# A change to a kernel

A Trainium2 kernel in raw Bass. Each change is traced through the code before it is run; then its result is given, and at the end why.

## The inputs

From the reference program:

~~~python
kernel_name = 'mk_prb_d1_jaxref_r8_197b30'
_drawn_inputs = setup_inputs
def setup_inputs(seed: int=0):
    np.random.seed(seed)
    _w = jnp.asarray
    def _L0_attn_setup():
        import jax, jax.numpy as jnp
        import numpy as np
        import math
        HIDDEN = 128
        HEADS = 16
        HEAD_DIM = HIDDEN // HEADS
        key = jax.random.key(seed)
        ks = jax.random.split(key, 7)
        B, S = (2, 256)
        scale = 1.0 / math.sqrt(HIDDEN)
        return {'x': jax.random.normal(ks[0], (B, S, HIDDEN), dtype=jnp.float32), 'Wq': jax.random.normal(ks[1], (HIDDEN, HIDDEN), dtype=jnp.float32) * scale, 'Wk': jax.random.normal(ks[2], (HIDDEN, HIDDEN), dtype=jnp.float32) * scale, 'Wv': jax.random.normal(ks[3], (HIDDEN, HIDDEN), dtype=jnp.float32) * scale, 'Wo': jax.random.normal(ks[4], (HIDDEN, HIDDEN), dtype=jnp.float32) * scale, 'quantum_phase': jax.random.normal(ks[5], (HEADS, HEAD_DIM), dtype=jnp.float32), 'quantum_amplitude': jnp.ones((HEADS, HEAD_DIM), dtype=jnp.float32)}
    _L0_attn_in = _L0_attn_setup()
    def _L0_ffn_setup():
        import jax, jax.numpy as jnp
        import numpy as np
        TOP_K = 2
        key = jax.random.key(seed)
        k1, k2, k3, k4 = jax.random.split(key, 4)
        B, S, H, F, E = (2, 256, 128, 352, 8)
        hidden_states = jax.random.normal(k1, (B, S, H), dtype=jnp.float32)
        wqkv = jax.random.normal(k2, (3 * E, H), dtype=jnp.float32) * 0.02
        w1 = jax.random.normal(k3, (E, 2 * F, H), dtype=jnp.float32) * 0.02
        w2 = jax.random.normal(k4, (E, H, F), dtype=jnp.float32) * 0.02
        return {'hidden_states': hidden_states, 'wqkv': wqkv, 'w1': w1, 'w2': w2}
    _L0_ffn_in = _L0_ffn_setup()
    _d = {'L0_attn_x': _L0_attn_in['x'], 'L0_attn_Wq': _L0_attn_in['Wq'], 'L0_attn_Wk': _L0_attn_in['Wk'], 'L0_attn_Wv': _L0_attn_in['Wv'], 'L0_attn_Wo': _L0_attn_in['Wo'], 'L0_attn_quantum_phase': _L0_attn_in['quantum_phase'], 'L0_attn_quantum_amplitude': _L0_attn_in['quantum_amplitude'], 'L0_ffn_wqkv': _L0_ffn_in['wqkv'], 'L0_ffn_w1': _L0_ffn_in['w1'], 'L0_ffn_w2': _L0_ffn_in['w2']}
    _x0 = _d['L0_attn_x']
    _d['L0_attn_x'] = jax.random.normal(jax.random.fold_in(jax.random.key(seed), 1), (1, 2048, 128), dtype=_x0.dtype)
    del _x0
    return _d
def setup_inputs(seed=0):
    import zlib
    import numpy as np
    out = dict(_drawn_inputs(seed))
    spreads = {'L0_attn_quantum_amplitude': (1.0, 0.6)}
    factors = {'L0_attn_Wq': 3.564,
     'L0_attn_Wk': 3.18,
     'L0_attn_quantum_phase': 3.175,
     'L0_ffn_wqkv': 8.0,
     'L0_ffn_w1': 8.0,
     'L0_ffn_w2': 8.0}
    for name, (base, spread) in spreads.items():
        noise = np.random.default_rng([zlib.crc32(name.encode()), seed]).standard_normal(out[name].shape)
        drawn = base * np.exp(spread * noise) if base else spread * noise
        out[name] = jnp.asarray(drawn.astype(out[name].dtype))
    for name, factor in factors.items():
        out[name] = (out[name] * factor).astype(out[name].dtype)
    return out
~~~

## The kernel

This version passes the check below. Parts that the changes do not touch are left out, as marked.

~~~python
from contextlib import ExitStack
import numpy as np
import concourse.bass as bass
from concourse import mybir
F32 = mybir.dt.float32
BF16 = mybir.dt.bfloat16
F16 = mybir.dt.float16
ALU = mybir.AluOpType
ACT = mybir.ActivationFunctionType
AX = mybir.AxisListType.X
P = 128
S = 2048
DM = 128
H = 16
D = 8
E = 8
F = 352
NT = S // P
CW = 512
NC = S // CW
# ... lines 21 to 26 left out
FP = NF * P
WITH_PLACE = DM + 4
ROWS = 2 * D
KQ = 1 + 3 * ROWS
HALF = S // 2
LARGE_GROUP, SMALL_GROUP = 3, 2
RING = LARGE_GROUP + SMALL_GROUP
PROBS = 3 * RING
PER_HEAD = NT * NC
SCORE_TILES = H * PER_HEAD
QUADS = PER_HEAD // NC
HALVES = 2
HW = CW // HALVES
SCORE_GROUPS = 2 * (SCORE_TILES // RING) + -(-(SCORE_TILES % RING) // LARGE_GROUP)
ROUNDS = -(-SCORE_TILES // RING)
SIDE_BANK = 5
FIRST_BANKS = (4, SIDE_BANK)
O_BANKS = (6, 7)
EXACT = 2
PLAIN = H - EXACT
JOBS = EXACT * NT * 2
FIRST_JOB_HEAD = 4
JOBS_A_HEAD = 8
JOB_QUAD = 4
PAIR_EXP_AT = 0
# ... lines 52 to 64 stand in the diff
ADD_AT = 12
ISQ8 = float(1.0 / np.sqrt(D))
TWO_PI = 2.0 * np.pi
PI_A = 6.28125
PI_B = float(np.float32(2.0 ** -20 * np.floor((TWO_PI - PI_A) * 2.0 ** 20)))
PI_C = float(TWO_PI - PI_A - PI_B)
ROUND = 12582912.0
# ... lines 72 to 78 stand in the diff
ROOT_STEPS = 2
LEAST = float(np.exp(-62.0))
MOST = 1e33
ONES = 3
STAGES = 4
OPERAND = 64.0
SHIFT_STEP = 2048.0
TO_SHIFT = OPERAND * OPERAND / SHIFT_STEP
ABOVE = 30.0 / ISQ8 * TO_SHIFT
def build(nc, x, Wq, Wk, Wv, Wo, phase, amp, wqkv, w1, w2, ident_in, desc_in, cs_in, sel_in, tri_in, below_in, count_in, heads_in, earlier_in, of_head_in, places_in, out):
    scratch = nc.dram_tensor("qk_parts", [2, H, 2, ROWS, S], F16, kind="Internal").ap()
    shift_rows = nc.dram_tensor("shift_rows", [H, S], F16, kind="Internal").ap()
    kept_x = nc.dram_tensor("kept_x", [P, S], F32, kind="Internal").ap()
    whole = nc.dram_tensor("whole_qk", [2, H, ROWS, S], F32, kind="Internal").ap()
    slots_x = nc.dram_tensor("slots_x", [GROUPS * GROUP * P, WITH_PLACE], F32, kind="Internal").ap()
    results = nc.dram_tensor("results", [2 * S + TILES * P, DM], F32, kind="Internal").ap()
    tiles_x = slots_x.rearrange("(n p) d -> p n d", p=P)
    results_v = results[0:2 * S, :].rearrange("(t p r) d -> p t r d", p=P, r=2)
    x_v = x.rearrange("a (t p) d -> p (a t) d", p=P)
    out_v = out.rearrange("a (t p) d -> p (a t) d", p=P)
    with ExitStack() as ctx:
        def sb(name, shape, dt):
            return ctx.enter_context(nc.sbuf_tensor(name, shape, dt))
        def sem(name):
            return ctx.enter_context(nc.semaphore(name))
        acc = sb("acc", [P, NT, DM], F32)
        xnT = sb("xnT", [P, S + 1], F32)
        big = sb("big", [P, 4, S], F32)
        whole_rotated = [big[:, i, :] for i in range(4)]
        probs = big[:].rearrange("p a n -> p (a n)").rearrange("p (a n) -> p a n", n=CW)
        store = sb("store", [P, 10 * S], F16)
        parts = store[:, 0:8 * S].rearrange("p (a b n) -> p a b n", a=4, b=2)
        attn = xnT[:, 0:S].rearrange("p (t d) -> p t d", d=DM)
# ... lines 112 to 114 left out
        staged = parts_f32[:, 0:STAGES * (2 * F + FP)].rearrange("p (a n) -> p a n", a=STAGES)
        w1_of = [staged[:, i, 0:2 * F] for i in range(STAGES)]
        w2_of = [staged[:, i, 2 * F:2 * F + FP].rearrange("p (f h) -> p f h", h=DM) for i in range(STAGES)]
        whole_x = parts_f32[:, 0:S]
        paired_x = parts_f32[:, 4 * S:5 * S]
        cs = sb("cs", [P, S], F32)
        hidT = cs[:, 0:2 * FP].rearrange("p (a f s) -> p a f s", a=2, f=NF)
        turned_gate = cs[:, 2 * FP:4 * FP].rearrange("p (a n) -> p a n", a=2)
        xg = cs[:, 4 * FP:4 * FP + 4 * DM].rearrange("p (a d) -> p a d", a=4)
# ... lines 124 to 148 left out
        wmat = sb("wmat", [P, 4, DM], F32)
# ... lines 150 to 158 left out
        mod_up = sb("mod_up", [P, 2], F32)
# ... lines 160 to 171 left out
        before = sb("before", [P, E, E], F32)
# ... lines 173 to 183 left out
        rotated = whole_rotated[0:2] + [second[:, i, :] for i in range(2)]
        squares = [big[:, 2 + i, 0:S // 2].bitcast(BF16) for i in range(2)]
        squares += [rotated[i][:, 0:S // 2].bitcast(BF16) for i in range(2, 4)]
# ... lines 187 to 196 left out
        osb = sb("osb", [P, CW], F32)
        osbT = sb("osbT", [P, CW], F32)
# ... lines 199 to 208 left out
        ps = ctx.enter_context(nc.psum_tensor("ps", [P, 8, CW], F32))
# ... lines 210 to 217 left out
        chosen_ready, rank_ps, slot_ready, owner_ready, zeros_ready, rows_ready, zeros_wr, scattered = (
            sem(n) for n in ("chosen_ready", "rank_ps", "slot_ready", "owner_ready", "zeros_ready", "rows_ready", "zeros_wr", "scattered"))
        norm_parts, kmean_ready = sem("norm_parts"), sem("kmean_ready")
        proj_ps, rot_ready, v_ps, v_ready, ones_ready = (sem(n) for n in ("proj_ps", "rot_ready", "v_ps", "v_ready", "ones_ready"))
# ... lines 222 to 236 left out
        staged_ld = [sem(f"staged_ld{i}") for i in range(STAGES)]
# ... lines 238 to 242 left out
        o_copied, o_turned, rden_ready, attn_ready = (sem(n) for n in ("o_copied", "o_turned", "rden_ready", "attn_ready"))
# ... lines 244 to 254 left out
        def first_of(g):
            return min(RING * (g // 2) + LARGE_GROUP * (g % 2), SCORE_TILES)
        def group_tiles(g):
            return range(first_of(g), first_of(g + 1))
        def bank_of(n):
            return n % RING
        def prob_of(n):
            return n % PROBS
        def tile_at(n):
            p, r = n // PER_HEAD, n % PER_HEAD
            s = r % 8
            return p, r // 8, s if s < NC else s - NC ^ 1, r % 2
        def tiles_of_quad(q):
            return range(NC * q, NC * q + NC)
        def groups_for(n):
            whole, rest = divmod(n, RING)
            return 2 * whole + -(-rest // LARGE_GROUP)
        def quads_for(n):
            return (n - 1) // NC + 1
        def job_in(half, k):
            r, i = k // NT, k % NT
            return r, i, half
        def near_keys(ap, i):
            first = (i - 2 + i % 2) // 2 % 4
            blocks = ap.rearrange("p (a n) -> p a n", n=2 * P)
            return blocks[:, 0::3, :] if first == 3 else blocks[:, first:first + 2, :]
        def jobs_before(p):
            return min(max(p - FIRST_JOB_HEAD, 0) * JOBS_A_HEAD, JOBS)
        def expert_step(r):
            m, step = divmod(r - EXPERTS_AT, ROUNDS_A_TILE)
            return (m, step) if 0 <= m <= TILES and step < 3 else (None, None)
        def result_round(m):
            return EXPERTS_AT + ROUNDS_A_TILE * (m + 1)
        def rounds():
            done, j, taken = 0, 0, [0, 0]
            for r in range(ROUNDS + 1):
                w = done // HALVES
                jobs, p = [], w // QUADS
                wanted = jobs_before(p + 1) - j if w % QUADS >= JOB_QUAD else 0
                half = (RING * r + 1) % 2
                for _ in range(min(wanted, 2 if wanted > (QUADS - w % QUADS) * NC // RING else 1)):
                    if taken[half] == JOBS // 2:
                        half = 1 - half
                    jobs.append((p, j, *job_in(half, taken[half])))
# ... lines 299 to 305 stand in the diff
        def quads_in(pieces):
            return [u // HALVES for u in pieces if u % HALVES == HALVES - 1]
        def groups_of_round(r):
            return range(2 * r, min(2 * r + 2, SCORE_GROUPS))
        def load_operands(eng, h, q, k, half, loaded):
            def one(ap):
                return ap.rearrange("o a r n -> (o a r) n")
            at = 64 * half
            cols = slice(HALF * half, HALF * half + HALF)
            eng.dma_start(q[at + 1:at + 1 + ROWS, :], one(scratch[0, bass.ds(h, 1), 0:1, :, :])).then_inc(loaded, 16)
            eng.dma_start(q[at + 1 + ROWS:at + KQ, :], one(scratch[0, bass.ds(h, 1), :, :, :])).then_inc(loaded, 16)
            eng.dma_start(k[at + 1:at + 1 + 2 * ROWS, :], one(scratch[1, bass.ds(h, 1), :, :, cols])).then_inc(loaded, 16)
            eng.dma_start(k[at + 1 + 2 * ROWS:at + KQ, :], one(scratch[1, bass.ds(h, 1), 0:1, :, cols])).then_inc(loaded, 16)
        def run_again(eng):
            eng.wait_ge(again_ready, 1)
            return eng.If(eng.value_load(again[0:1, 0:1], min_val=0, max_val=H * S) != 0)
        @block.sync
        def _(sp):
            for i in range(4):
                sp.dma_start(acc[:, 4 * i:4 * i + 4, :], x_v[:, 4 * i:4 * i + 4, :]).then_inc(x_in[i], 16)
            sp.dma_start(ident[:], ident_in).then_inc(ident_ld, 16)
            sp.dma_start(desc[:], desc_in).then_inc(const_ld, 16)
            sp.dma_start(sel[:], sel_in).then_inc(const_ld, 16)
            sp.dma_start(wqkv_sb[:], wqkv).then_inc(const_ld, 16)
            for i, w in enumerate((Wq, Wk, Wv, Wo)):
                sp.dma_start(wmat[:, i, :], w).then_inc(wmat_ld, 16)
            for dst, src in ((of_head, of_head_in), (heads, heads_in), (earlier, earlier_in)):
                sp.dma_start(dst[:], src).then_inc(head_ld, 16)
            sp.dma_start(cs[:], cs_in).then_inc(cs_ld, 16)
# ... lines 335 to 380 left out
            def stage_weights(m):
                if m == 0:
                    sp.wait_ge(owner_ready, 1)
                    sp.wait_ge(scratch_wr, 8 * 16)
                    sp.wait_ge(norm_parts, 4)
                    sp.wait_ge(v_ready, 4)
                after(sp, y_ready, m - STAGES + 1)
                e = sp.value_load(expert_of[0:1, m:m + 1], min_val=0, max_val=E - 1)
                k = m % STAGES
                sp.dma_start(w1_of[k], w1[bass.ds(e, 1), :, :].rearrange("o p f -> (o p) f")).then_inc(staged_ld[k], 16)
                sp.dma_start(w2_of[k], w2[bass.ds(e, 1), :, :, :].rearrange("o p f h -> (o p) f h")).then_inc(staged_ld[k], 16)
# ... lines 392 to 398 left out
            store_part(1, 1)
            store_shifts(0)
            sp.wait_ge(scratch_wr, 4 * 16)
            sp.wait_ge(rows_ready, 1)
            sp.wait_ge(order_ready, 1)
            h = sp.value_load(head_order[0:1, 0:1], min_val=0, max_val=H - 1)
            load_operands(sp, h, qa[0], ka[:, 0, :], 0, aug_ld[0])
            sp.wait_ge(shift_wr, 16)
            for half in range(2):
                load_shift(0, h, half)
            load_head(1)
            sp.wait_ge(wrap_ready, 1)
            sp.wait_ge(xt_ready, NC)
            sp.dma_start(kept_x, xnT[:, 0:S]).then_inc(x_kept, 16)
            for r, _, _ in rounds():
                m, step = expert_step(r)
                for p in range(2, PLAIN):
                    issued = groups_for(PER_HEAD * (p - 1))
                    if r == -(-issued // 2):
                        sp.wait_ge(score_ready, issued)
                        load_head(p)
                if r - 1 in PARTS_AT:
                    for part in range(2):
# ... lines 422 to 432 stand in the diff
                    sp.wait_ge(order_ready, 2)
                    for i in range(EXACT):
                        h = sp.value_load(head_order[0:1, PLAIN + i:PLAIN + i + 1], min_val=0, max_val=H - 1)
                        for half in range(2):
                            load_operands(sp, h, qe[:, i, :], ka[:, 2 + i, :], half, exact_ld)
                if step == 1 and m + STAGES - 1 < TILES:
                    stage_weights(m + STAGES - 1)
                if step == 1 and m % 2 == 1 and m // 2 + 2 < ROW_PAIRS:
                    load_rows(m // 2 + 2)
                if r == EXACT_AT:
                    load_exact_shifts()
            load_results()
            def attend_whole():
                sp.wait_ge(attn_ready, H)
                sp.dma_start(cs[:], cs_in).then_inc(whole_cs, 16)
                sp.wait_ge(fin_ready, 4)
                sp.dma_start(whole_x, kept_x).then_inc(whole_x_ld, 16)
                sp.wait_ge(w_rot, 16)
                for i in range(4):
                    g, which = i // 2, i % 2
                    for half in range(2):
                        sp.dma_start(whole[which, 8 * g:8 * g + 8, 8 * half:8 * half + 8, :].rearrange("h r n -> r h n"),
                                     whole_rotated[i][64 * half:64 * half + 64, :]).then_inc(whole_wr, 16)
# ... lines 456 to 470 left out
        def _(pool):
# ... lines 472 to 477 left out
            nc.gpsimd.tensor_tensor(squared_w[:], wmat[:, 0:2, :], wmat[:, 0:2, :], ALU.mult).then_inc(squared_ready, 1)
            for c in range(NC):
                if c < NC - 1:
# ... lines 481 to 483 left out
                nc.gpsimd.tensor_tensor(paired_x[:, CW * c:CW * c + CW], xnT[:, CW * c:CW * c + CW], xnT[:, CW * c + 1:CW * c + CW + 1],
# ... lines 485 to 503 left out
            pool.wait_ge(slot_ready, 1)
# ... lines 505 to 509 left out
            result_at = {RING * result_round(m) // NC + 1: m for m in range(TILES)}
            for w in range(SCATTER_AT, H * QUADS):
                i = w - SCATTER_AT
                if i < 2 * NT:
                    pool.wait_ge(pv_done, w * HALVES)
# ... lines 515 to 518 left out
                if w % QUADS == 0 and w // QUADS + 1 < H:
                    pool.wait_ge(pv_done, w * HALVES)
                    head_values(w // QUADS + 1)
# ... lines 522 to 524 left out
        def _(act):
# ... lines 526 to 533 left out
            for c in range(NC):
                act.wait_ge(xt_ps, c + 1)
                nc.scalar.copy(xnT[:, CW * c:CW * c + CW], ps[:, c % 2, :]).then_inc(xt_ready, 1)
            act.wait_ge(xt_ready, 1)
            nc.scalar.copy(xnT[:, S:S + 1], xnT[:, 0:1]).then_inc(wrap_ready, 1)
# ... lines 539 to 544 left out
            def high_part(i):
                act.wait_ge(rot_ready, 4 * (i + 1))
                nc.scalar.copy(parts[:, i, 0, :], rotated[i]).then_inc(hi_ready, 1)
# ... lines 548 to 571 left out
            def gate_of(m):
                act.wait_ge(a_ready, m + 1)
                after(act, hidT_ready, m - 1)
                nc.scalar.activation(turned_gate[:, m % 2, :], ps[:, SIDE_BANK, 0:FP], ACT.Tanh, scale=0.5).then_inc(gate_ready, 1)
            def weights(g):
                tiles = group_tiles(g)
                act.wait_ge(score_ready, g + 1)
                if tiles[-1] >= PROBS:
                    act.wait_ge(pv_done, quads_for(tiles[-1] - PROBS + 1) * HALVES)
# ... lines 581 to 583 left out
            def project(r):
                for q in range(4):
                    act.wait_ge(at_ps, 4 * r + q + 1)
                    nc.scalar.copy(attnT[:, 0:S].rearrange("p (c b j) -> p b c j", c=NC, j=32)[:, 4 * q:4 * q + 4, :, :],
                                   ps[:, q, :].rearrange("p (b c j) -> p b c j", b=4, c=NC)).then_inc(at_ready, 1)
# ... lines 589 to 601 left out
            with run_again(act):
                with act.Fori(0, H) as h:
                    for t in range(NT):
                        act.wait_ge(w_score, h * NT + (t + 1))
                        nc.scalar.activation(probs[:, 0:NC, :], ps[:, 0:NC, :], ACT.Exp, scale=ISQ8).then_inc(w_exp, 1)
                project(1)
        @block.vector
        def _(dve):
            chain = [0]
            def then(ins):
                chain[0] += 1
                ins.then_inc(dve_step, 1)
                dve.wait_ge(dve_step, chain[0])
            for t in range(NT):
                if t % 4 == 0:
                    dve.wait_ge(x_in[t // 4], 16)
                ins = nc.vector.bn_stats(stats[:, t, :], acc[:, t, :])
            then(ins)
            for t in range(NT):
                ins = nc.vector.bn_aggr(mv[:, t, :], stats[:, t, :])
            then(ins)
# ... lines 623 to 631 left out
            then(nc.vector.reciprocal(rstd[:], ve[:, 1, :]))
            then(nc.vector.tensor_tensor(ve[:, 2, :], rstd[:], rstd[:], ALU.mult))
            then(nc.vector.tensor_tensor(ve[:, 3, :], ve[:, 2, :], ve[:, 0, :], ALU.mult))
            then(nc.vector.tensor_scalar(ve[:, 2, :], ve[:, 3, :], -0.5, 1.5, ALU.mult, ALU.add))
            then(nc.vector.tensor_tensor(rstd[:], rstd[:], ve[:, 2, :], ALU.mult))
            for t in range(NT):
                nc.vector.tensor_scalar(xn[:, t, :], acc[:, t, :], mv[:, t, 0:1], rstd[:, t:t + 1],
                                        ALU.subtract, ALU.mult).then_inc(xn_ready, 1)
            dve.wait_ge(sin_ready, 1)
            then(nc.vector.tensor_tensor(ang[:, 6, :], ang[:, 5, :], ang[:, 5, :], ALU.mult))
            then(nc.vector.tensor_scalar(ang[:, 7, :], ang[:, 6, :], -2.0, 1.0, ALU.mult, ALU.add))
            then(nc.vector.tensor_tensor(mod[:], ang[:, 7, :], ang[:, 1, :], ALU.mult))
            then(nc.vector.tensor_scalar(mod_up[:], mod[:, 0:2], OPERAND, None, ALU.mult))
            dve.wait_ge(wmat_ld, 4 * 16)
            nc.vector.tensor_scalar(wo_mod[:], wmat[:, 3, :], mod[:, 2:3], float(1.0 / np.sqrt(2.0)), ALU.mult, ALU.mult).then_inc(wo_ready, 1)
            dve.wait_ge(cs_ld, 16)
            def rest(i):
                if i >= 2:
                    nc.vector.tensor_copy(parts[:, i, 0, :], rotated[i]).then_inc(hi_ready, 1)
                dve.wait_ge(hi_ready, i + 1)
                nc.vector.tensor_tensor(parts[:, i, 1, :], rotated[i], parts[:, i, 0, :], ALU.subtract).then_inc(parts_ready, 1)
            def rotate(n):
                i, c = n // NC, n % NC
# ... lines 655 to 660 stand in the diff
                                                    accum_out=square_sum[:, i:i + 1]))
                nc.vector.tensor_copy(square_kept[:, i - 2:i - 1], square_sum[:, i:i + 1]).then_inc(norm_parts, 1)
            def other_of_second():
                of_square = mean_square[:, :, HALF_HEADS:H]
                x, root, step, twice = (roots[:, i, :, :] for i in range(4))
                then(nc.vector.tensor_scalar(x, of_square, SPREAD * SPREAD, None, ALU.mult))
                then(nc.vector.tensor_scalar(root_bits, x_bits, 1, None, ALU.logical_shift_right))
                then(nc.vector.tensor_scalar(root_bits, root_bits, -1.0, ROOT_GUESS, ALU.mult, ALU.add))
                for _ in range(ROOT_STEPS):
                    then(nc.vector.tensor_tensor(step, root, root, ALU.mult))
                    then(nc.vector.tensor_tensor(twice, step, x, ALU.mult))
                    then(nc.vector.tensor_scalar(step, twice, -0.5, 1.5, ALU.mult, ALU.add))
                    then(nc.vector.tensor_tensor(root, root, step, ALU.mult))
                nc.vector.tensor_tensor(other[:, HALF_HEADS:H, :].rearrange("p h t -> p t h"), x, root, ALU.mult).then_inc(other_ready, 1)
            def key_weights(g):
                dve.wait_ge(const_ld, 3 * 16)
                dve.wait_ge(norm_parts, 2 * g + 2)
                nc.vector.tensor_scalar(sel16[:, g, :], sel[:], (square_sum[:, 1:2], square_kept[:, 1:2])[g], 1.0 / S,
                                        ALU.mult, ALU.mult).then_inc(kmean_ready, 1)
            def mean_squares(g):
                heads_of = slice(HALF_HEADS * g, HALF_HEADS * g + HALF_HEADS)
                dve.wait_ge(square_ps, g + 1)
                nc.vector.tensor_copy(mean_square[:, :, heads_of],
                                      ps[:, FIRST_BANKS[g], 0:NT * HALF_HEADS].rearrange("p (t h) -> p t h", t=NT)).then_inc(square_ready, 1)
            def shifts(g):
                dve.wait_ge(other_ps, g + 1)
                nc.vector.tensor_scalar(shift[:, g, :], ps[:, SIDE_BANK, P:2 * P], -TO_SHIFT, None, ALU.mult).then_inc(shift_ready, 1)
            def reach_of_heads():
# ... lines 689 to 693 left out
                then(nc.vector.tensor_scalar(reach[:, 0:1], ps[:, SIDE_BANK, 0:1], reach[:, 1:2], None, ALU.mult))
                nc.vector.tensor_tensor(reach[:, 2:3], reach[:, 0:1], ps[:, SIDE_BANK, 1:2], ALU.mult).then_inc(reach_ready, 1)
            def take_reach():
                dve.wait_ge(reach_ps, 1)
                then(nc.vector.tensor_copy(rank[:, 0, :], ps[0:1, SIDE_BANK, 2:2 + H]))
# ... lines 699 to 707 left out
            def order_heads(first, last, n):
                count = last - first
                by_place = rank[:, 1, 0:n].unsqueeze(1).to_broadcast([1, count, n])
                pairs = [rank_pairs[:, i, 0:count, 0:n] for i in range(3)]
                then(nc.vector.tensor_tensor(pairs[0], by_place, heads[:, first:last].unsqueeze(2).to_broadcast([1, count, n]), ALU.is_equal))
                then(nc.vector.tensor_tensor(pairs[2], pairs[0], heads[:, 0:n].unsqueeze(1).to_broadcast([1, count, n]), ALU.mult))
                then(nc.vector.tensor_reduce(rank[:, 2, first:last], pairs[2], AX, ALU.add))
                nc.vector.tensor_scalar(head_order[:, first:last], rank[:, 2, first:last], float(H - 1), None, ALU.min).then_inc(order_ready, 1)
# ... lines 716 to 725 left out
            for n in range(8):
                rotate(n)
# ... lines 728 to 739 left out
            for n in range(8, 12):
                rotate(n)
# ... lines 742 to 776 left out
            def assign_slots():
# ... lines 778 to 788 left out
                nc.vector.tensor_copy(slot[:], slot_f[:]).then_inc(slot_ready, 1)
# ... lines 790 to 799 left out
            def take_a(m):
# ... lines 801 to 803 left out
                nc.vector.scalar_tensor_tensor(turned_gate[:, k, :], turned_gate[:, k, :], 1.0, ps[:, SIDE_BANK, 0:FP],
                                               ALU.add, ALU.mult).then_inc(a_taken, 1)
            def take_g(m):
# ... lines 807 to 810 left out
                nc.vector.scalar_tensor_tensor(hidT[:, k, :, :].rearrange("p f s -> p (f s)"), turned_gate[:, k, :], 0.5,
                                               ps[:, SIDE_BANK, 0:FP], ALU.mult, ALU.mult).then_inc(hidT_ready, 1)
            def result_out(m):
                dve.wait_ge(y_ready, m + 1)
                after(dve, y_wr[m % 4], m // 4 * 16)
                nc.vector.tensor_scalar(y[:, m % 4, :], ps[:, SIDE_BANK, FP:FP + DM], weight_of[:, m:m + 1], None,
# ... lines 817 to 848 left out
            def copy_out(p):
                dve.wait_ge(pv_done, QUADS * (p + 1) * HALVES)
# ... lines 851 to 865 left out
                dve.wait_ge(m_ready, j + 1)
                nc.vector.tensor_reduce(m4[:, NT * r + i, c:c + 1], ps[:, O_BANKS[(p - 1) % 2], :], AX, ALU.max).then_inc(m_reduced, 1)
            def make_exact_shift(p):
                dve.wait_ge(m_reduced, JOBS)
                nc.vector.tensor_reduce(mx[:], m4[:], AX, ALU.max).then_inc(mx_ready, 1)
                dve.wait_ge(mxT_ready, 1)
                nc.vector.tensor_scalar(exact_shift[:], ps[0:EXACT * NT, O_BANKS[(p - 1) % 2], 0:P], -1.0 / SHIFT_STEP, -ABOVE,
                                        ALU.mult, ALU.add).then_inc(exact_shift_ready, 1)
            for r, jobs, pieces in rounds():
                m, step = expert_step(r)
                for job in jobs:
                    take_max(*job)
                if r in SQUARES_AT:
                    square_late(2 + SQUARES_AT.index(r))
                if r == SECOND_AT:
                    key_weights(1)
                    mean_squares(1)
                    dve.wait_ge(square_ready, 2)
                    other_of_second()
                if r == SECOND_AT + 2:
                    shifts(1)
                if r == SECOND_AT + 3:
                    order_rest()
                for w in quads_in(pieces):
                    p, k = w // QUADS, w % QUADS
                    if p >= 1 and k == 0:
                        copy_out(p - 1)
                    if p == 1 and k == 2:
                        dve.wait_ge(x_kept, 16)
                    if p >= 1 and k == 2:
                        normalise(p - 1)
                    if jobs_before(p) < JOBS and jobs_before(p + 1) == JOBS and k == QUADS - 2:
                        make_exact_shift(p)
                    if p == H - 1 and k == ADD_AT:
                        add_results()
                if step == 0:
                    if m < TILES:
                        rows_out(m)
                    if m > 0:
                        result_out(m - 1)
                if step == 1 and m < TILES:
                    take_a(m)
                if step == 2 and m < TILES:
# ... lines 909 to 919 stand in the diff
                if r == EXPERTS_AT + 3:
                    rows_of_results()
            copy_out(H - 1)
            normalise(H - 1)
            dve.wait_ge(sums_kept, H)
            all_sums = weight_sums[:].rearrange("p h t -> p (h t)")
            then(nc.vector.tensor_scalar(in_range[:, 0, :], all_sums, LEAST, None, ALU.is_ge))
            then(nc.vector.scalar_tensor_tensor(in_range[:, 1, :], all_sums, MOST, in_range[:, 0, :], ALU.is_le, ALU.mult))
            nc.vector.tensor_reduce(fine[:], in_range[:, 1, :], AX, ALU.add).then_inc(fine_ready, 1)
            def add_attention(r, q):
                dve.wait_ge(fin_ps, 4 * r + q + 1)
                nc.vector.tensor_tensor(total[:, 4 * q:4 * q + 4, :], acc[:, 4 * q:4 * q + 4, :],
                                        ps[:, SUM_BANKS[q], :].rearrange("p (t d) -> p t d", t=4), ALU.add).then_inc(fin_ready, 1)
            dve.wait_ge(y_added, 8)
            dve.wait_ge(fine_ps, 1)
            then(nc.vector.tensor_scalar(missing[:], ps[0:1, 7, 0:1], -1.0, float(H * S), ALU.mult, ALU.add))
            nc.vector.tensor_copy(again[:], missing[:]).then_inc(again_ready, 1)
            for q in range(4):
                add_attention(0, q)
            def attend_whole():
                dve.wait_ge(whole_cs, 16)
                for n in range(16):
                    i, c = n // NC, n % NC
                    dve.wait_ge(w_proj, n + 1)
                    nc.vector.scalar_tensor_tensor(whole_rotated[i][:, CW * c:CW * c + CW], ps[:, n % 2, :], mod[:, i // 2:i // 2 + 1],
                                                   cs[:, CW * c:CW * c + CW], ALU.mult, ALU.mult).then_inc(w_rot, 1)
# ... lines 946 to 948 left out
                with dve.Fori(0, H) as h:
# ... lines 950 to 952 left out
                    for i in range(NT):
                        dve.wait_ge(w_max, h * NT + (i + 1))
                        nc.vector.tensor_reduce(whole_mx[:, i:i + 1], ps[:, 0:NC, :].rearrange("p c n -> p (c n)"), AX, ALU.max).then_inc(w_taken, 1)
# ... lines 956 to 960 left out
                    nc.vector.transpose(osbT[:], osb[:]).then_inc(w_turned, 1)
                    dve.wait_ge(w_turned, h + 1)
                    nc.vector.reciprocal(rden[:], turned[:, :, D:D + 1]).then_inc(w_rden, 1)
                    dve.wait_ge(w_rden, h + 1)
                    nc.vector.tensor_tensor(attn[:, :, bass.ds(h * D, D)], turned[:, :, 0:D], rden[:].to_broadcast([P, NT, D]), ALU.mult).then_inc(w_head, 1)
            with run_again(dve):
                attend_whole()
                for q in range(4):
                    add_attention(1, q)
        @block.tensor
        def _(pe):
            pe.wait_ge(ident_ld, 16)
            pe.wait_ge(const_ld, 3 * 16)
            nc.tensor.transpose(ps[:, 2, 0:3 * E], wqkv_sb[:], ident[0:3 * E, 0:3 * E]).then_inc(wqkv_ps, 1)
            def turn_x(c):
                if c >= 2:
                    pe.wait_ge(xt_ready, c - 1)
                for k in range(4):
                    pe.wait_ge(xn_ready, 4 * c + k + 1)
                    ins = nc.tensor.transpose(ps[:, c % 2, P * k:P * k + P], xn[:, 4 * c + k, :], ident[:])
                ins.then_inc(xt_ps, 1)
            def rotate(n):
                i, c = n // NC, n % NC
# ... lines 984 to 997 stand in the diff
                    pe.wait_ge(paired_ready, t // 4 + 1)
                if t % 4 == 0 and t >= 8:
                    pe.wait_ge(v_ready, t // 4 - 1)
                ins = nc.tensor.matmul(ps[:, 6 + t // 4 % 2, DM * (t % 4):DM * (t % 4) + DM],
                                       paired_x[:, P * t:P * t + P], wmat[:, 2, :], start=True, stop=True)
                if t % 4 == 3:
                    ins.then_inc(v_ps, 1)
            def square_sums(g):
                pe.wait_ge(norm_parts, 2 * g + 2)
                pe.wait_ge(kmean_ready, g + 1)
                for t in range(NT):
                    at = t * HALF_HEADS
                    ins = nc.tensor.matmul(ps[:, FIRST_BANKS[g], at:at + HALF_HEADS], squares[2 * g][:, P * t:P * t + P], sel16[:, g, :],
                                           start=True, stop=True)
                ins.then_inc(square_ps, 1)
            def turn_other(g):
                pe.wait_ge(other_ready, g + 1)
                nc.tensor.transpose(ps[:, SIDE_BANK, P:2 * P],
                                    other[:, HALF_HEADS * g:HALF_HEADS * g + HALF_HEADS, :].rearrange("p h t -> p (h t)"),
                                    ident[:]).then_inc(other_ps, 1)
            def column_norms():
                pe.wait_ge(squared_ready, 1)
                pe.wait_ge(ones_ready, ONES)
                for which in range(2):
                    ins = nc.tensor.matmul(ps[:, SIDE_BANK, which:which + 1], squared_w[:, which, :], ones[:, 0:1], start=True, stop=True)
                ins.then_inc(norms_ps, 1)
            def sum_by_head():
                pe.wait_ge(reach_ready, 1)
                pe.wait_ge(head_ld, 3 * 16)
                nc.tensor.matmul(ps[0:1, SIDE_BANK, 2:2 + H], reach[:, 2:3], of_head[:], start=True, stop=True).then_inc(reach_ps, 1)
            def mix_tokens(t):
                ins = nc.tensor.matmul(ps[:, 5, 3 * E * t:3 * E * t + 3 * E], xnT[:, P * t:P * t + P], wqkvT[:], start=True, stop=True)
                if t == NT - 1:
                    ins.then_inc(mix_ps, 1)
# ... lines 1032 to 1041 left out
            rotate(0)
            turn_x(2)
            rotate(1)
            column_norms()
            turn_x(3)
            rotate(2)
            rotate(3)
            sum_by_head()
            for n in range(4, 8):
                rotate(n)
            for t in range(8):
                values(t)
            rotate(8)
            rotate(9)
            rotate(10)
# ... lines 1057 to 1060 left out
            rotate(11)
# ... lines 1062 to 1066 left out
            def widen(m, b, ready):
                if m == 0:
                    pe.wait_ge(order_ready, 2)
                    pe.wait_ge(slot_ready, 1)
                pe.wait_ge(staged_ld[m % STAGES], (m // STAGES + 1) * 32)
# ... lines 1072 to 1076 left out
                for f, (f0, n) in enumerate(FCH):
                    for c in range(0, n, 32):
                        ins = nc.tensor.matmul(ps[c:c + 32, SIDE_BANK, P * f:P * f + P],
                                               w1_of[m % STAGES][:, F * b + f0 + c:F * b + f0 + c + 32],
                                               xgT[:, m % 2, :], start=True, stop=True, tile_position=(0, c))
                ins.then_inc(ready, 1)
            def result(m):
                pe.wait_ge(hidT_ready, m + 1)
                after(pe, y_copied, m)
                for f, (f0, n) in enumerate(FCH):
                    for c in range(0, P, 32):
                        ins = nc.tensor.matmul(ps[c:c + 32, SIDE_BANK, FP:FP + DM], hidT[0:n, m % 2, f, c:c + 32],
                                               w2_of[m % STAGES][0:n, f, :], start=f == 0, stop=f == NF - 1, tile_position=(0, c))
                ins.then_inc(y_ready, 1)
            def expert_work(r):
# ... lines 1092 to 1095 left out
                elif step == 1 and m < TILES:
                    widen(m, 0, a_ready)
                elif step == 2 and m < TILES:
                    widen(m, 1, g_ready)
            def project(r, q):
# ... lines 1101 to 1104 left out
                for k in range(4):
                    ins = nc.tensor.transpose(ps[:, q, P * k:P * k + P], attn[:, 4 * q + k, :], ident[:])
                ins.then_inc(at_ps, 1)
            def project_out(r, q):
                for k in range(4):
                    t = 4 * q + k
                    ins = nc.tensor.matmul(ps[:, SUM_BANKS[q], DM * k:DM * k + DM], attnT[:, P * t:P * t + P], wo_mod[:], start=True, stop=True)
                ins.then_inc(fin_ps, 1)
# ... lines 1113 to 1118 left out
                pe.wait_ge(at_ready, 4 * r + 4)
                for q in range(4):
                    project_out(r, q)
            def operands(p):
                if p < PLAIN:
                    return qa[p % 2][:], ka[:, p % 2, :]
                return qe[:, p - PLAIN, :], ka[:, 2 + p - PLAIN, :]
            def scores(g):
                after(pe, exp_done, g - 1)
                for n in group_tiles(g):
                    p, o, c, b = tile_at(n)
                    if n % PER_HEAD == 0 and p < PLAIN:
                        pe.wait_ge(aug_ld[p % 2], (p // 2 + 1) * 10 * 16)
                    elif n % PER_HEAD == 0:
                        pe.wait_ge(exact_shift_ld, EXACT * 2 * 16)
                    q, k = operands(p)
                    at = 64 * b
                    ins = nc.tensor.matmul(ps[:, bank_of(n), :], k[at:at + KQ, P * o:P * o + P], q[at:at + KQ, CW * c:CW * c + CW],
                                           start=True, stop=True, tile_position=(at, 0))
                ins.then_inc(score_ready, 1)
            def weighted_values(u):
                w, half = u // HALVES, u % HALVES
                p, k = w // QUADS, w % QUADS
                tiles = tiles_of_quad(w)
# ... lines 1143 to 1150 stand in the diff
                    after(pe, m_reduced, jobs_before(p))
                    if jobs_before(p) == JOBS:
                        pe.wait_ge(exact_shift_ready, 1)
                if k == 0 and half == 0:
                    return
                if k == 0:
                    cols = slice(0, CW)
                for n in tiles:
                    _, o, c, b = tile_at(n)
                    ins = nc.tensor.matmul(ps[32 * c:32 * c + 32, O_BANKS[p % 2], cols], vh[:, p % 2, o + 8 * b, :],
                                           probs[:, prob_of(n), cols], start=k == 0, stop=u == QUADS * HALVES * (p + 1) - 1, tile_position=(0, 32 * c))
                ins.then_inc(pv_done, HALVES if k == 0 else 1)
            def max_job(p, j, r, i, c):
                if j == 0:
                    pe.wait_ge(exact_ld, EXACT * 8 * 16)
                pe.wait_ge(o_copied, p)
                after(pe, m_reduced, j)
                at = 64 * c
                nc.tensor.matmul(ps[:, O_BANKS[(p - 1) % 2], :], qe[at:at + KQ, r, P * i:P * i + P],
                                 near_keys(ka[at:at + KQ, 2 + r, :], i), start=True, stop=True,
                                 tile_position=(at, 0)).then_inc(m_ready, 1)
            def turn_maxima(p):
                pe.wait_ge(mx_ready, 1)
                nc.tensor.transpose(ps[0:EXACT * NT, O_BANKS[(p - 1) % 2], 0:P], mx[:], ident[:]).then_inc(mxT_ready, 1)
            def between(w):
                p, k = w // QUADS, w % QUADS
                if jobs_before(p) < JOBS and jobs_before(p + 1) == JOBS and k == QUADS - 2:
                    turn_maxima(p)
            pe.wait_ge(wo_ready, 1)
            pe.wait_ge(rot_ready, 12)
            pe.wait_ge(v_ready, 4)
            for r, jobs, pieces in rounds():
                for job in jobs[:-1]:
                    max_job(*job)
                for g in groups_of_round(r):
                    scores(g)
                    if g == 2 * r:
                        for job in jobs[-1:]:
# ... lines 1189 to 1196 stand in the diff
                if r == SECOND_AT + 2:
                    turn_other(1)
                for u in pieces:
                    weighted_values(u)
                    if u % HALVES == HALVES - 1:
                        between(u // HALVES)
                expert_work(r)
            project_all(0)
            def attend_whole():
                pe.wait_ge(whole_x_ld, 16)
                for n in range(16):
                    i, c = n // NC, n % NC
                    g, which = i // 2, i % 2
                    after(pe, w_rot, n - 1)
                    for half in range(2):
                        ins = nc.tensor.matmul(ps[64 * half:64 * half + 64, n % 2, :], wmat[:, which, 64 * g:64 * g + 64],
                                               whole_x[:, CW * c:CW * c + CW], start=True, stop=True, tile_position=(0, 64 * half))
                    ins.then_inc(w_proj, 1)
                with pe.Fori(0, H) as h:
                    pe.wait_ge(whole_ld, h * 32 + 32)
                    pe.wait_ge(w_rows, h * 2 + 3)
                    for i in range(NT):
                        if i > 0:
                            pe.wait_ge(w_taken, h * NT + i)
                        for c in range(NC):
                            ins = nc.tensor.matmul(ps[:, c, :], whole_q[:, P * i:P * i + P], whole_k[:, CW * c:CW * c + CW], start=True, stop=True)
                        ins.then_inc(w_max, 1)
# ... lines 1224 to 1226 left out
                    for t in range(NT):
                        for c in range(NC):
                            ins = nc.tensor.matmul(ps[:, c, :], whole_k[:, P * t:P * t + P], whole_q[:, CW * c:CW * c + CW], start=True, stop=True)
                        ins.then_inc(w_score, 1)
                        pe.wait_ge(w_exp, h * NT + (t + 1))
                        for c in range(NC):
                            ins = nc.tensor.matmul(ps[32 * c:32 * c + 32, 4, :], vh[:, 0, t, :], probs[:, c, :],
                                                   start=t == 0, stop=t == NT - 1, tile_position=(0, 32 * c))
                        ins.then_inc(w_pv, 1)
# ... lines 1236 to 1281 left out
~~~

## The check

Each version is built for the chip and then run in the instruction-level simulator with its race detector on. The run must end, and the outputs must be finite and agree with the reference within bounds. A version can fail by a data race, a semaphore race, a deadlock, NaN or inf, wrong values, a read of memory that it has not written, or a refusal by the build. The simulator fills memory that was never written with NaN and refuses most reads of bytes that still belong to an earlier tile.

## Change 1, to the kernel above

~~~diff
--- before.py
+++ after.py
@@ -52,13 +52,16 @@
 TOP_EXP_AT = 7
 RANK_AT = 7
 GATES_AT = 8
-SECOND_AT = 22
+SECOND_AT = 23
 EXPERTS_AT = 37
 SCATTER_AT = 11
 ROUNDS_A_TILE = 4
 LATE_AT = 10
-PARTS_AT = (15, 17)
-SQUARES_AT = (19, 20)
+LATE = 2 * (16 - 12)
+ROTATIONS = 12 + LATE
+PARTS_AT = (15, 18)
+SQUARES_AT = (20, 21)
+STAGE_AT = 28
 HALF_HEADS = H // 2
 EARLY = HALF_HEADS - EXACT
 EXACT_AT = 156
@@ -72,7 +75,7 @@
 PI_DOWN = 3.1415925
 LOWEST = -3.0e38
 EPS = 1e-5
-PROJ_BANKS = (2, 3, 0, 1, 2, 3, 0, 1, 2, 3, 0, 1, 7, 5, 7, 5)
+PROJ_BANKS = (2, 3, 0, 1, 2, 3, 0, 1, 2, 3, 0, 1)
 SUM_BANKS = (4, 6, 5, 0)
 SPREAD = 4.3
 ROOT_GUESS = float(0x5F3759DF)
@@ -299,7 +302,7 @@
                     taken[half] += 1
                     j += 1
                 ready = min(RING * r, SCORE_TILES) // NC * HALVES
-                even = (RING * HALVES * r - NC) // NC
+                even = (RING * HALVES * r - NC) // NC - (2, 1, 1)[r - 2] if 2 <= r < 5 else (RING * HALVES * r - NC) // NC
                 pieces = range(done, max(ready if r == ROUNDS else min(ready, even), done))
                 done = pieces.stop
                 yield r, jobs, pieces
@@ -422,11 +425,12 @@
                         store_part(2 + PARTS_AT.index(r - 1), part)
                 if r == SECOND_AT + 3:
                     store_shifts(1)
+                if r == STAGE_AT:
+                    for first in range(STAGES - 1):
+                        stage_weights(first)
                 if r == EXPERTS_AT - 2:
                     load_rows(0)
                     load_rows(1)
-                    for first in range(STAGES - 1):
-                        stage_weights(first)
                     sp.dma_start(carried[:], slots_x[0:TILES * P, DM:WITH_PLACE].rearrange("(n p) k -> p n k", p=P)).then_inc(carried_ld, 16)
                 if r == EXPERTS_AT:
                     sp.wait_ge(rows_ready, 2)
@@ -655,6 +659,12 @@
                 dve.wait_ge(proj_ps, n + 1)
                 nc.vector.scalar_tensor_tensor(rotated[i][:, CW * c:CW * c + CW], ps[:, PROJ_BANKS[n], :], mod_up[:, i // 2:i // 2 + 1],
                                                cs[:, CW * c:CW * c + CW], ALU.mult, ALU.mult).then_inc(rot_ready, 1)
+            def rotate_late(j):
+                n, side = 12 + j // 2, j % 2
+                i, first = n // NC, CW * (n % NC) + HW * side
+                dve.wait_ge(proj_ps, 12 + j + 1)
+                nc.vector.scalar_tensor_tensor(rotated[i][:, first:first + HW], ps[:, SIDE_BANK, HW * side:HW * side + HW], mod_up[:, i // 2:i // 2 + 1],
+                                               cs[:, first:first + HW], ALU.mult, ALU.mult).then_inc(rot_ready, 1)
             def square_late(i):
                 dve.wait_ge(parts_ready, i + 1)
                 then(nc.vector.scalar_tensor_tensor(squares[i], parts[:, i, 0, :], 1.0 / (OPERAND * OPERAND), parts[:, i, 0, :], ALU.mult, ALU.mult,
@@ -909,11 +919,11 @@
                     take_g(m)
                 if r == RANK_AT:
                     assign_slots()
-                if LATE_AT <= r < LATE_AT + 4:
+                if LATE_AT <= r < LATE_AT + LATE:
                     dve.wait_ge(rot_ready, 12 + r - LATE_AT)
-                    rotate(12 + r - LATE_AT)
+                    rotate_late(r - LATE_AT)
                 if r in PARTS_AT:
-                    dve.wait_ge(rot_ready, 16)
+                    dve.wait_ge(rot_ready, (12, ROTATIONS)[PARTS_AT.index(r)])
                     rest(2 + PARTS_AT.index(r))
                 if r == GATES_AT:
                     place_tokens()
@@ -984,14 +994,21 @@
                 g, which = i // 2, i % 2
                 if n < 4:
                     pe.wait_ge(xt_ready, max(c + 1, n + 1))
-                elif n < 12:
+                else:
                     pe.wait_ge(rot_ready, n - 3)
-                else:
-                    pe.wait_ge(rot_ready, max(n - 1, 12))
-                    pe.wait_ge(slot_ready, 1)
                 for half in range(2):
                     ins = nc.tensor.matmul(ps[64 * half:64 * half + 64, PROJ_BANKS[n], :], wmat[:, which, 64 * g:64 * g + 64],
                                            xnT[:, CW * c:CW * c + CW], start=True, stop=True, tile_position=(0, 64 * half))
+                ins.then_inc(proj_ps, 1)
+            def rotate_late(j):
+                n, side = 12 + j // 2, j % 2
+                i, first = n // NC, CW * (n % NC) + HW * side
+                pe.wait_ge(rot_ready, 12 + j)
+                pe.wait_ge(slot_ready, 1)
+                for half in range(2):
+                    ins = nc.tensor.matmul(ps[64 * half:64 * half + 64, SIDE_BANK, HW * side:HW * side + HW],
+                                           wmat[:, i % 2, 64 * (i // 2):64 * (i // 2) + 64], xnT[:, first:first + HW],
+                                           start=True, stop=True, tile_position=(0, 64 * half))
                 ins.then_inc(proj_ps, 1)
             def values(t):
                 if t % 4 == 0:
@@ -1143,8 +1160,6 @@
                 cols = slice(HW * half, HW * half + HW)
                 if half == 0:
                     pe.wait_ge(exp_done, groups_for(tiles[-1] + 1))
-                if u == QUADS * HALVES:
-                    pe.wait_ge(rot_ready, 16)
                 if k == 0 and half == 0:
                     pe.wait_ge(vh_ready, p + 1)
                     after(pe, o_copied, p - 1)
@@ -1189,8 +1204,8 @@
                             max_job(*job)
                 if r == RANK_AT:
                     rank_tokens()
-                if LATE_AT <= r < LATE_AT + 4:
-                    rotate(12 + r - LATE_AT)
+                if LATE_AT <= r < LATE_AT + LATE:
+                    rotate_late(r - LATE_AT)
                 if r == SECOND_AT:
                     pe.wait_ge(slot_ready, 1)
                     square_sums(1)
~~~

### Trace

1. The hunks, in order.
- Constants: `SECOND_AT` 22→23, `LATE = 8`, `ROTATIONS = 20`, `PARTS_AT = (15, 18)`, `SQUARES_AT = (20, 21)`, `STAGE_AT = 28`.
- `PROJ_BANKS` is cut to 12 entries, so banks 7 and 5 leave it.
- `rounds()`: `even` shrinks by 2, 1, 1 at rounds 2, 3, 4.
- SP: the first three `stage_weights` move from round 35 to 28 (`staged` over `store`, semaphores `staged_ld`).
- DVE: new `rotate_late(j)` reads half of bank 5 and writes half a column block of `rotated[3]`; it uses `proj_ps` and `rot_ready`.
- DVE loop: late rotations run in rounds 10..17; `rest` waits for 12 or 20.
- PE: `rotate` loses its n≥12 branch; new `rotate_late(j)` reads `xnT` and writes bank 5.
- PE: `pe.wait_ge(rot_ready, 16)` at u = 32 is removed.
- PE loop: `rotate_late(r - LATE_AT)` in rounds 10..17.

2. Semaphore counts. Early `rotate(0..11)` keeps its `then_inc(proj_ps, 1)`, giving 12. Late j=0 brings 13 and DVE waits for `12 + j + 1` = 13; j=4 waits 17; j=7 waits 20. `rot_ready` is 12 after the early part and 20 at the end. PE j waits for `12 + j`: 12, 16, 19 for j = 0, 4, 7. Each is the increment of the preceding DVE read. No cycle: PE j needs DVE j-1, and DVE j needs PE j. The counts agree.

3. Bank 5 among the late pieces. Could PE overwrite or collide with a half being read? The j=1 matmul waits for `rot_ready` 13, which the j=0 read gives on completion. Both halves of the bank are therefore never in use at once. Each matmul has `start=True, stop=True` and no accumulation crosses them. The first use waits for `slot_ready`, as the old n=13 use of bank 5 did with `rot_ready` 12. `square_sums(1)` in bank 5 at round 23 waits for `norm_parts` 4, after every late read. Closed for the printed users; the token-ranking lines are left out.

4. Bank 7 and the removed wait. `O_BANKS[1]` is 7, first written by p=1. The old wait kept it from n=12 and n=14. No late piece touches bank 7 now, and `values` reads are covered by `pe.wait_ge(v_ready, 4)`. The bank is safe without it.

5. `rest`. `rotated[2]` is n=8..11, complete at `rot_ready` 12, so round 15 with a wait of 12 is right. `rotated[3]` is n=12..15, complete at 20 in round 17; `rest(3)` is in round 18. `square_late` runs at 20 and 21 and waits for `parts_ready` 3 and 4. Closed by `(12, ROTATIONS)`.

6. Earlier staging. `staged` takes 4*(704+384) = 4352 fp32, which is 8704 fp16, covering parts 0, 1 and the first 512 elements of part 2. `stage_weights(0)` waits for `scratch_wr` 128, `norm_parts` 4 and `v_ready` 4. These cover the stores and the squares' reads. SP issues the part stores at rounds 16 and 19 and `store_shifts(1)` at 26, all before 28, so SP does not block its own producers. Closed by those waits.

7. Pieces at rounds 2..4. `ready` is 4, 6, 10; `even` is 4-2 = 2, 6-1 = 5, 9-1 = 8. `done` goes to 2, 5, 8, and at round 5 to min(12, 11) = 11. The maximum with `done` keeps the ranges sound, and delaying pieces only needs older probs. For the ring, tiles up to 24 at round 4 need pv of tile 24-15 = 9, hence `quads_for(10)` = 3 quads, `pv_done` 6. By the end of round 3, 5 pieces are issued. Does ACT's wait for 6 block PE? Round 4's groups are tiles 20..22 and 23..24. Their exps are awaited by later scores: group 9 waits for `exp_done` 8, the exp of group 7 (tiles 18, 19), which needs `quads_for(5)` = 2 quads, `pv_done` 4: issued. Group 10 (tiles 25..27), in round 5, waits for the exp of group 8 (tiles 20..22), which needs tile 7, 2 quads: 4. Group 11 waits for group 9's exp, which needs 6; round 4 ended at 8. No cycle.

8. The source of the late matmuls. The buffer is `xnT`, and `attn = xnT[:, 0:S].rearrange(...)` is the same memory. Who writes `attn` while late rotations run? The DVE loop has `if p == 1 and k == 2: dve.wait_ge(x_kept, 16)` and then `normalise(p - 1)`. The wait for the saved copy of x stands there because `normalise(0)` overwrites `xnT`. Its body is left out, but `project` takes all heads from `attn`, and the fallback writes `attn[:, :, bass.ds(h * D, D)]`, eight columns of each of the 16 token blocks.

9. The round of that write. Quad w = 18 gives p=1, k=2, and ends with piece 37. Round 14: `ready` 34, `even` (140-4)//4 = 34. Round 15: `ready` 36, `even` 36. Round 16: `ready` 40, `even` 156//4 = 39, so pieces are 36, 37, 38 and `quads_in` gives 18. `normalise(0)` therefore stands in DVE round 16, before the `LATE_AT` block of that round.

10. Late rotations still open then. Before the change they ended in round 13, and DVE had already awaited `proj_ps` 16. Now j=6 is in round 16 and j=7 in round 17. They read `xnT[:, 1536:1792]` and `xnT[:, 1792:2048]`, token blocks 12, 13 and 14, 15. `normalise(0)` writes columns in each of these blocks.

11. Is j=6 ordered with the write? PE j=6 waits for `rot_ready` 18, given by DVE j=5 in round 15. DVE reaches `normalise(0)` having awaited `proj_ps` 18 (j=5) and `pv_done` 32 from `copy_out(0)`; piece 31 is issued in round 13. Neither follows the j=6 matmul, whose `proj_ps` 19 is awaited only after `normalise(0)`. `x_kept` covers only SP's DMA read. Nothing printed orders the PE read against the DVE write.

12. j=7 is worse in value: its `rot_ready` 19 comes from DVE j=6, which follows `normalise(0)` in the DVE queue. The Trainium skill gives VectorE strict FIFO, so j=7 projects attention output in place of normalised x for those columns. The rotated keys of the second head group are then wrong.

13. Forecast. The unordered pair is `normalise(0)` writing `attn` against `rotate_late(6)` reading `xnT`; it is met before the ordered but corrupt read of j=7. The race detector should report the data race first, with wrong values behind it. Other moves close by their waits.

Verdict before the run: it fails with a data race (chance of passing: 5 in 100).

### Result

The version failed with a data race.

~~~text
RaceCondition: Single-core race (core 0)
WRITE(xnT) without proper synchronization with prior op READ(xnT) which is PE instruction #330, but this WRITE is only synchronized with PE instructions through #315.
Prior Instruction I-5831 :  PE Matmult out=[dt.float32@ps_set+264704:[[4096, 64], [1, 256]]] in=[dt.float32@xnT_set+1536:[[2049, 128], [1, 256]], dt.float32@wmat_set+192:[[512, 128], [1, 64]]] start_tensor_calc=True stop_tensor_calc=True tile_size=(128, 64) tile_position=(0, 64)  update:S[proj_ps]++1
Current Instruction I-4041 : DVE TensorTensor out=[dt.float32@xnT_set:R[DVE_tmp_4046][[2049, 128], [128, 16], [1, 8]]] in=[dt.float32@osbT_set:[[512, 128], [32, 16], [1, 8]], dt.float32@rden_set:[[16, 128], [1, 16], [0, 8]]] op=AluOpType.mult  update:S[attn_ready]++1
~~~

## Trying a fix

Steps 8 to 11 found it: DVE I-4041 is `normalise(0)` writing `attn`; PE I-5831, reading `xnT` from 1536, is `rotate_late(6)`, #330, while DVE is synchronized through #315. Moving that normalisation behind late piece 7 closes steps 11 and 12.

~~~diff
--- before.py
+++ after.py
@@ -901,7 +901,7 @@
                     if p >= 1 and k == 0:
                         copy_out(p - 1)
-                    if p == 1 and k == 2:
+                    if p == 1 and k == 4:
                         dve.wait_ge(x_kept, 16)
-                    if p >= 1 and k == 2:
+                    if p >= 1 and k == (4 if p == 1 else 2):
                         normalise(p - 1)
                     if jobs_before(p) < JOBS and jobs_before(p + 1) == JOBS and k == QUADS - 2:
~~~

Quad 20 ends with piece 41. Round 17 yields pieces 39 and 40, round 18 yields 41 to 43, so `normalise(0)` moves to DVE round 18, after `rotate_late(7)` has awaited `proj_ps` 20. Counts and space stay the same, and `copy_out(1)` still follows at quad 32. The risk is a left-out user expecting `attn_ready` or `osbT` earlier, or a hidden fault in the earlier staging. Chance of passing: 87 in 100.

The patched version passed the check.

The run shows no race and no wrong value in the simulator; the patched version was not run on a chip. The patch cures the fault: `normalise(0)` now follows `rotate_late(7)` in the DVE queue, whose wait for `proj_ps` 20 covers the last read. It gives up only the early place of that normalisation, round 16 against 18. The forecast's doubt about left-out users of `attn_ready` and `osbT` is settled for the simulator.

## Why change 1 failed

The rule, from the code and the message, is that a write must be ordered, by a wait or a chain of waits, after every earlier read of the same bytes by another engine. The kernel before the change had it: DVE awaited `proj_ps` 16 in round 13, three rounds before the write.

A chip would be harmed: the Trainium skill's overview, "Trainium Architecture — The Big Picture", says that engines run in parallel and are ordered only through semaphores. By the code, j=7 would read overwritten columns even without a race.

The trace in hindsight. Steps 8 to 11 decided it, with the alias `attn`, the round of piece 37 and the late wait for `proj_ps` 19.

Step 11 is false in one place: "piece 31 is issued in round 13". In round 13 `even` is (130-4)//4 = 31, so the range stops at piece 30; piece 31 is in round 14. The finding stands.

Step 12's second fault, j=7 reading overwritten data, is gone from the patched version too, where the write comes in round 18.

Step 6 used `FP` = 384, whose `NF` is left out, and the unseen start of `parts_f32`. Step 8 inferred the body of `normalise`, which the message settles. The pass of the patched version removes the doubts of steps 3 to 7 for the simulator only.

To carry over. When a change spreads reads of a buffer over more rounds, list every alias of that buffer and find the round of its first overwrite. Then check that this write is ordered after the last read before it, by a wait on the writing engine or through a chain of waits, counting its place within the round.
